# A change to a kernel

A Trainium2 kernel in raw Bass. Each change is traced through the code before it is run; then its result is given, and at the end why.

## The kernel

This version passes the check below. Parts that the changes do not touch are left out, as marked.

~~~python
from contextlib import ExitStack
import concourse.bass as bass
from concourse import mybir
P = 128
D = 128
DE = 16
FO = 64
IN_WORDS = 20
W_IN, DST_IN = 16, 17
# ... lines 10 to 16 stand in the diff
EPS = 1e-5
def up(a, b):
    return (a + b - 1) // b * b
def wait(eng, s, value):
    if not isinstance(value, int) or value > 0:
        eng.wait_ge(s, value)
def looped(eng, steps, body):
    body(0)
    with eng.Fori(1, steps) as i:
        body(i)
def looped_to_last(eng, steps, body):
    body(0)
    with eng.Fori(1, steps - 1) as i:
# ... lines 30 to 43 stand in the diff
    STEPS = C // COLS
    HW = NB // 4 * COLS
    assert HW <= 512 and NB % 8 == 0 and C % (2 * COLS) == 0 and CHUNKS % RING == 0 and NB < STEPS
    recs = nc.dram_tensor("recs", [SLOTS, WORDS], f32).ap()
    dst_tab = nc.dram_tensor("dst_tab", [NB * P, 3 * D], bf16).ap()
    node_dr = nc.dram_tensor("node_dr", [NB * P, 2 * D], f32).ap()
    blk_dr = nc.dram_tensor("blk_dr", [GC * P], i32).ap()
    hop_tab = nc.dram_tensor("hop_tab", [NB * P, 2 * FO], f32).ap()
    x1_dr = nc.dram_tensor("x1_dr", [NB * P, D], f32).ap()
    hop2_tab = nc.dram_tensor("hop2_tab", [NB * P, FO + 1], f32).ap()
    ctx = ExitStack()
    with ctx:
        def sb(name, shape, dt=f32, stack=ctx):
            return stack.enter_context(nc.sbuf_tensor(name, shape, dt))
        def sem(name):
            return ctx.enter_context(nc.semaphore(name))
        big_a = sb("big_a", [P, NB, 3 * D // 2])
        big_b = sb("big_b", [P, NB, D])
        src_tab = big_a[:, :, :].bitcast(bf16).rearrange("p b (s f) -> p b s f", s=3)
        ident = sb("ident", [P, P])
        iota_n = sb("iota_n", [P, P])
        eps = sb("eps", [P, 1])
        blk_row = sb("blk_row", [1, GC * P], i32)
        def tile_blocks(eng, first, n):
            _, blocks = nc.values_load_multi_w_load_instructions(
                blk_row[0:1, bass.ds(first, n)], engines=[eng.engine], min_val=0, max_val=NB - 1,
                skip_runtime_bounds_check_because="the table was clamped to the blocks' numbers")
            return list(blocks)
        with ExitStack() as st:
            spare = big_b[:, :, :].rearrange("p b f -> p (b f)")
            at = [0]
            def from_spare(words):
                at[0] += words
                assert at[0] <= NB * D
                return spare[:, at[0] - words:at[0]]
            src_i = from_spare(C).bitcast(i32)
            lo = from_spare(C)
            cmp = from_spare(GC * NB).rearrange("p (c b) -> p c b", b=NB)
            base = from_spare(NB * COLS).rearrange("p (b c) -> p b c", c=COLS)
            hi = sb("hi", [P, C], bf16, stack=st)
            iota_b = sb("iota_b", [P, NB, COLS], bf16, stack=st)
# ... lines 85 to 88 left out
            hot = sb("hot", [P, 2, NB, COLS], bf16, stack=st)
            prod = sb("prod", [P, NB, COLS], stack=st)
# ... lines 91 to 109 left out
            stats = sb("stats", [P, 2, 6], stack=st)
            mv = sb("mv", [P, 2, 2], stack=st)
            sd = sb("sd", [P, 2], stack=st)
            rstd = sb("rstd", [P, 2], stack=st)
            nmr = sb("nmr", [P, 2], stack=st)
            ps = st.enter_context(nc.psum_tensor("ps1", [P, 8, 512], f32))
# ... lines 116 to 124 left out
            s_st, s_mv, s_sd, s_rs, s_nm = sem("n_stats"), sem("n_mean_var"), sem("n_std"), sem("n_rstd"), sem("n_shift")
# ... lines 126 to 145 left out
            def _(sp):
                sp.dma_start(src_i, src).then_inc(s_src, 16)
                sp.dma_start(wn[:, :], w_node).then_inc(s_w, 16)
                sp.dma_start(bn[:, :], b_node.partition_broadcast(P)).then_inc(s_w, 16)
# ... lines 150 to 153 left out
                def load(i):
                    for u in range(2):
                        wait(sp, s_built, (i * 2 + u - 1) * 4)
                        sp.dma_start(edge[:, u, :, :], e_v[:, bass.ds((i * 2 + u) * COLS, COLS), :]).then_inc(s_edge[u], 16)
# ... lines 158 to 193 left out
            def _(v):
# ... lines 195 to 208 left out
                def one_hot(n, u):
                    return v.tensor_tensor(hot[:, u, :, :], hi[:, bass.ds(n * COLS, COLS)].unsqueeze(1).to_broadcast([P, NB, COLS]),
                                           iota_b[:, :, :], ALU.is_equal)
# ... lines 212 to 235 left out
                def rank(i):
                    for u in range(2):
# ... lines 238 to 251 left out
                        v.tensor_copy(rec[:, u, :, LO_AT:LO_AT + 1], lo[:, bass.ds(n * COLS, COLS)].unsqueeze(2)).then_inc(s_built, 1)
                        v.wait_ge(s_rank, n + 1)
                        v.tensor_tensor(prod[:, :, :].rearrange("p (g b) c -> p g (b c)", g=4), hot[:, u, :, :].rearrange("p (g b) c -> p g (b c)", g=4),
                                        ps[:, 0:4, 0:HW], ALU.mult).then_inc(s_prod, 1)
                        v.wait_ge(s_prod, n + 1)
                        v.tensor_reduce(pos_f[:, u, :], prod[:, :, :].rearrange("p b c -> p c b"), AX.X, ALU.add).then_inc(s_red, 1)
                        v.wait_ge(s_red, n + 1)
                        v.tensor_copy(pos[:, u, :], pos_f[:, u, :]).then_inc(s_pos, 1)
                def node(i):
                    v.wait_ge(s_x, i * 16 + 16)
                    for t in range(2):
                        v.bn_stats(stats[:, t, :], xn[:, t, :]).then_inc(s_st, 1)
                    v.wait_ge(s_st, i * 2 + 2)
                    v.sem_inc(s_turn_v, 1)
                    for t in range(2):
                        v.bn_aggr(mv[:, t, :], stats[:, t, :]).then_inc(s_mv, 1)
                    v.wait_ge(s_sd, i + 1)
                    v.reciprocal(rstd[:, :], sd[:, :]).then_inc(s_rs, 1)
                    v.wait_ge(s_rs, i + 1)
                    v.scalar_tensor_tensor(out=nmr[:, :], in0=mv[:, :, 0], scalar=-1.0, in1=rstd[:, :],
                                           op0=ALU.mult, op1=ALU.mult).then_inc(s_nm, 1)
                    wait(v, s_nst, i * 32)
                    v.wait_ge(s_h, i * 2 + 2)
                    v.tensor_tensor(node_st[:, :, 1, :], xn[:, :, :], h[:, :, :], ALU.add).then_inc(s_ev, 1)
                    v.wait_ge(s_mm, i + 1)
                    v.tensor_tensor(tmp[:, :, :, :].rearrange("p t s f -> p t (s f)"), ps[:, 5:7, 0:2 * D],
                                    bn[:, 0:2 * D].unsqueeze(1).to_broadcast([P, 2, 2 * D]), ALU.add).then_inc(s_ev, 1)
                    v.tensor_tensor(node_st[:, :, 0, :], ps[:, 5:7, 2 * D:3 * D],
                                    bn[:, 2 * D:3 * D].unsqueeze(1).to_broadcast([P, 2, D]), ALU.add).then_inc(s_ev, 1)
# ... lines 281 to 291 left out
            def _(act):
                act.wait_ge(s_eps, 1)
                def node(i):
                    wait(act, s_ev, i * 3)
                    act.dma_start(xn[:, :, :], x_v[:, bass.ds(i * 2, 2), :]).then_inc(s_x, 16)
                    act.wait_ge(s_mv, i * 2 + 2)
                    act.activation(sd[:, :], mv[:, :, 1], ACT.Sqrt, bias=eps[:, :]).then_inc(s_sd, 1)
                    act.wait_ge(s_nm, i + 1)
                    for t in range(2):
                        act.activation(h[:, t, :], xn[:, t, :], ACT.Relu, bias=nmr[:, t:t + 1], scale=rstd[:, t:t + 1]).then_inc(s_h, 1)
                    act.wait_ge(s_tp, i + 1)
                    act.activation(hT[:, :, :].rearrange("p a b -> p (a b)"), ps[:, 4, 0:2 * P], ACT.Copy).then_inc(s_hT, 1)
                    act.wait_ge(s_nsp, i * 10 + 10)
                    act.sem_inc(s_turn_a, 1)
                    act.wait_ge(s_ev, i * 3 + 3)
                    act.dma_start(tab_v[:, bass.ds(i * 2, 2), :], dst_st[:, :, :, :].rearrange("p t s f -> p t (s f)")).then_inc(s_nst, 16)
                    act.dma_start(nod_v[:, bass.ds(i * 2, 2), :], node_st[:, :, :, :].rearrange("p t s f -> p t (s f)")).then_inc(s_nst, 16)
# ... lines 309 to 311 left out
            def _(pe):
                pe.wait_ge(s_c, 6)
                pe.wait_ge(s_id, 1)
                def quarter(u, g):
                    return hot[:, u, g * NB // 4:(g + 1) * NB // 4, :].rearrange("p b c -> p (b c)")
                for g in range(4):
                    last = pe.matmul(ps[:, g, 0:HW], ones[:, :], zero[:, :], start=True, stop=False, skip_group_check=True)
                last.then_inc(s_used, 2)
                with pe.Fori(0, STEPS // 2) as i:
                    for u in range(2):
                        pe.wait_ge(s_hot, i * 2 + u + 1)
                        for g in range(4):
                            last = pe.matmul(ps[:, g, 0:HW], ones[:, :], quarter(u, g), start=False, stop=False, skip_group_check=True)
                        last.then_inc(s_used, 1)
                pe.wait_ge(s_base, 1)
                for g in range(4):
                    pe.matmul(ps[:, g, 0:HW], ident[:, :], base[:, g * NB // 4:(g + 1) * NB // 4, :].rearrange("p b c -> p (b c)"),
                              start=True, stop=False, skip_group_check=True)
                pe.wait_ge(s_w, 32)
                def rank(i):
                    for u in range(2):
                        n = i * 2 + u
                        pe.wait_ge(s_hot2, n + 1)
                        wait(pe, s_prod, n)
                        for g in range(4):
                            pe.matmul(ps[:, g, 0:HW], rest[:, :], quarter(1 - u, g), start=False, stop=False, skip_group_check=True)
                            last = pe.matmul(ps[:, g, 0:HW], below[:, :], quarter(u, g), start=False, stop=False, skip_group_check=True)
                        last.then_inc(s_rank, 1)
                def node(i):
                    pe.wait_ge(s_h, i * 2 + 2)
                    for t in range(2):
                        last = pe.transpose(ps[:, 4, t * P:(t + 1) * P], h[:, t, :], ident[:, :])
                    last.then_inc(s_tp, 1)
                    pe.wait_ge(s_hT, i + 1)
                    wait(pe, s_ev, i * 3)
                    for t in range(2):
                        last = pe.matmul(ps[:, 5 + t, 0:3 * D], hT[:, t, :], wn[:, :], start=True, stop=True)
                    last.then_inc(s_mm, 1)
                with_nodes(pe, rank, node)
        with ExitStack() as st:
            w_f = sb("w_f", [P, 2, D], stack=st)
            w_part = sb("w_part", [P, 3, 2, D], bf16, stack=st)
            we = sb("we", [P, D], bf16, stack=st)
            w2 = sb("w2", [P, D], stack=st)
            b2 = sb("b2", [P, CH, D], bf16, stack=st)
            ones = sb("ones_l0", [P, P], bf16, stack=st)
            ident_b = sb("ident_b", [P, P], bf16, stack=st)
            rec = sb("rec_l0", [P, RING, CH, WORDS], stack=st)
            gat = sb("gat_l0", [P, RING, CH, 3, D], bf16, stack=st)
# ... lines 361 to 373 stand in the diff
            s_gat = [sem(f"e_gathered{r}") for r in range(RING)]
            s_hot, s_tp, s_cp, s_z = sem("e_hot"), sem("e_transposed"), sem("e_copied"), sem("e_pre1")
            s_hid, s_mp, s_m, s_ag, s_add = sem("e_hid"), sem("e_pre2"), sem("e_msg"), sem("e_tile_sums"), sem("e_added")
            s_turn, s_load_turn = sem("e_turn"), sem("e_load_turn")
            rec_v = recs.rearrange("(k t p) w -> k p t w", t=CH, p=P)
            ZEROED = 4 + 6 + 1
            HOTS = 5
            block = st.enter_context(nc.Block())
            @block.sync
            def _(sp):
                sp.dma_start(w_f[:, 0, :], w_edge).then_inc(s_w, 16)
                sp.dma_start(w_f[:, 1, :], e_b2.partition_broadcast(P)).then_inc(s_w, 16)
                sp.dma_start(w2[:, :], e_w2).then_inc(s_w, 16)
                def load(i, r):
                    k = i * RING + r
                    wait(sp, s_tp, k - RING + 1)
                    sp.sem_inc(s_load_turn, 1)
                    wait(sp, s_gat[r], i * (16 * CH))
                    sp.dma_start(rec[:, r, :, :], rec_v[bass.ds(k, 1), :, :, :].rearrange("k p t w -> (k p) t w")).then_inc(s_rec[r], 16)
                looped(sp, CHUNKS // RING, lambda i: [load(i, r) for r in range(RING)])
            @block.gpsimd
            def _(pool):
                def gather(i, r):
                    k = i * RING + r
                    pool.wait_ge(s_rec[r], i * 16 + 16)
                    pool.sem_inc(s_turn, 1)
                    if not isinstance(i, int) or i > 0:
                        pool.wait_ge(s_z, k - RING + 1)
                        pool.sem_inc(s_turn, 1)
                    for t in range(CH):
                        pool.indirect_dma_start(gat[:, r, t, :, :].rearrange("p s f -> p (s f)"), None, dst_tab,
                                                bass.IndirectOffsetOnAxis(ap=rec[:, r, t, DST_AT:DST_AT + 1].bitcast(i32), axis=0)).then_inc(s_gat[r], 16)
                looped(pool, CHUNKS // RING, lambda i: [gather(i, r) for r in range(RING)])
            @block.vector
            def _(v):
# ... lines 409 to 412 left out
                begun(v.memset(dup[:, :, :, :], 0.0))
                begun(v.memset(b2[:, :, :], 0.0))
                begun(v.memset(ones[:, :], 1.0))
                begun(v.tensor_copy(ident_b[:, :], ident[:, :]))
                v.wait_ge(s_zero, 4)
                def one_hot(k, i, r):
                    v.wait_ge(s_rec[r], i * 16 + 16)
                    wait(v, s_ag, k - RING + 1)
                    v.tensor_tensor(hot[:, r, :, :], rec[:, r, :, LO_AT:LO_AT + 1].to_broadcast([P, CH, P]),
                                    iota_n[:, :].unsqueeze(1).to_broadcast([P, CH, P]), ALU.is_equal).then_inc(s_hot, 1)
                    wait(v, s_tp, k - 1)
                    parts = rec[:, r, :, 0:PART_WORDS].bitcast(bf16)
                    for at, n in ((0, 3), (4, 2), (6, 1)):
                        v.tensor_copy(dup[:, r % 2, :, at * DE:(at + n) * DE], parts[:, :, 0:n * DE]).then_inc(s_hot, 1)
                    v.wait_ge(s_hot, k * HOTS + 1)
                    v.tensor_copy(hot_b[:, r % 2, :, :], hot[:, r, :, :]).then_inc(s_hot, 1)
                def add(k, r, blocks):
                    v.wait_ge(s_ag, k + 1)
                    for t in range(CH):
                        into = big_b[:, bass.ds(blocks[t], 1), :].rearrange("p a f -> p (a f)")
                        wait(v, s_add, k * CH + t)
                        v.tensor_tensor(into, into, ps[:, SUMS + r % 2, t * D:(t + 1) * D], ALU.add).then_inc(s_add, 1)
                def chunk(i):
                    first, last = isinstance(i, int) and i == 0, isinstance(i, int) and i > 0
                    skip = CH if first else 0
# ... lines 438 to 445 stand in the diff
                v.wait_ge(s_w, 48)
                for s in range(3):
                    v.tensor_copy(w_part[:, s, :, :], w_f[:, :, :]).then_inc(s_wp, 1)
                    v.wait_ge(s_wp, 2 * s + 1)
                    v.tensor_tensor(w_f[:, :, :], w_f[:, :, :], w_part[:, s, :, :], ALU.subtract).then_inc(s_wp, 1)
                    v.wait_ge(s_wp, 2 * s + 2)
                for s, (a, b) in enumerate(((0, 64), (64, 96), (96, 128))):
                    begun(v.tensor_copy(we[a:b, :], w_part[a:b, s, 0, :]))
# ... lines 454 to 467 stand in the diff
                    act.activation(msg[:, r % 2, :], ps[:, PRE2, :], ACT.Silu).then_inc(s_m, 1)
                def silu_hid(k, r):
# ... lines 470 to 482 stand in the diff
                pe.wait_ge(s_w, 48)
                pe.wait_ge(s_zero, ZEROED)
# ... lines 485 to 504 stand in the diff
                def pre2(k, r):
                    pe.wait_ge(s_hid, k + 1)
                    pe.matmul(ps[:, PRE2, :], ones[:, :], b2[:, :, :].rearrange("p t f -> p (t f)"), start=True, stop=False, skip_group_check=True)
                    for t in range(CH):
                        last = pe.matmul(ps[:, PRE2, t * D:(t + 1) * D], hid[:, r % 2, t * P:(t + 1) * P], w2[:, :], start=False, stop=True,
                                         skip_group_check=True)
                    last.then_inc(s_mp, 1)
                def sums(k, r):
                    pe.wait_ge(s_m, k + 1)
                    wait(pe, s_add, (k - 1) * CH)
                    for t in range(CH):
                        last = pe.matmul(ps[:, SUMS + r % 2, t * D:(t + 1) * D], hot[:, r, t, :], msg[:, r % 2, t * D:(t + 1) * D],
# ... lines 517 to 553 stand in the diff
            s_pe, s_t, s_u1, s_u2 = sem("u_products"), sem("u_copied"), sem("u_part"), sem("u_silu")
            s_x1, s_st, s_mv, s_rs, s_nm, s_h2, s_hop = (sem("u_x1"), sem("u_stats"), sem("u_mean_var"), sem("u_rstd"),
                                                         sem("u_shift"), sem("u_h2"), sem("u_hop"))
            s_turn2, s_sd2, s_turn_v2 = sem('u_turn'), sem('u_std'), sem('u_turn_v')
            s_xa = sem("u_x1_part")
            s_out = [sem("u_stored0"), sem("u_stored1")]
            nod_v = node_dr.rearrange("(b p) f -> p b f", p=P)
            x1_v = x1_dr.rearrange("(b p) f -> p b f", p=P)
# ... lines 562 to 564 left out
            def _(sp):
                sp.dma_start(wu[:, :], w_update).then_inc(s_w, 16)
                sp.dma_start(bu[:, :], n_b2.partition_broadcast(P)).then_inc(s_w, 16)
                def quads(i):
                    for u in range(2):
                        wait(sp, s_x1, (i * 2 + u) - 1)
                        sp.dma_start(nd[:, u, :, :], nod_v[:, bass.ds(i * 8 + 4 * u, 4), :]).then_inc(s_nd[u], 16)
                looped(sp, NQ // 2, quads)
            @block.gpsimd
            def _(pool):
                def quads(i):
                    for u in range(2):
                        n = i * 2 + u
                        pool.wait_ge(s_x1, n + 1)
                        pool.sem_inc(s_turn2, 1)
                        pool.dma_start(x1_v[:, bass.ds(i * 8 + 4 * u, 4), :], x1[:, u, :, :]).then_inc(s_out[u], 16)
                        pool.wait_ge(s_hop, n + 1)
                        pool.sem_inc(s_turn2, 1)
                        pool.dma_start(hop_v[:, bass.ds(i * 8 + 4 * u, 4), :], hop[:, u, :, :]).then_inc(s_out[u], 16)
# ... lines 584 to 667 stand in the diff
                rec = sb(name + "_rec", [P, RING, CH, WORDS], stack=st)
                gat = sb(name + "_gat", [P, RING, CH, 2 * FO + 4], stack=st)
                hot = sb(name + "_hot", [P, RING, CH, P], stack=st)
                ps = st.enter_context(nc.psum_tensor(name + "_ps", [P, 8, 512], f32))
                s_rec = [sem(f"{name}_recs{r}") for r in range(RING)]
                s_gat = [sem(f"{name}_gathered{r}") for r in range(RING)]
                s_hot, s_ag, s_add, s_zero, s_turn = (sem(name + "_hots"), sem(name + "_group_sums"), sem(name + "_added"),
                                                      sem(name + "_zeroed"), sem(name + "_turn"))
                s_load_turn = sem(name + "_load_turn")
                rec_v = recs.rearrange("(k t p) w -> k p t w", t=CH, p=P)
                def bank(r, t):
                    return ps[:, 2 * r + t // 2, t % 2 * 256:t % 2 * 256 + cols]
                block = st.enter_context(nc.Block())
                @block.sync
                def _(sp):
                    def load(i, r):
                        k = i * RING + r
                        wait(sp, s_hot, (k - RING + 1) * CH)
                        sp.sem_inc(s_load_turn, 1)
                        wait(sp, s_gat[r], i * (16 * CH))
                        sp.dma_start(rec[:, r, :, :], rec_v[bass.ds(k, 1), :, :, :].rearrange("k p t w -> (k p) t w")).then_inc(s_rec[r], 16)
                    looped(sp, CHUNKS // RING, lambda i: [load(i, r) for r in range(RING)])
                @block.gpsimd
                def _(pool):
                    if ones_at is not None:
                        pool.memset(gat[:, :, :, ones_at:ones_at + 1], 1.0).then_inc(s_zero, 1)
                    def gather(i, r):
                        k = i * RING + r
                        pool.wait_ge(s_rec[r], i * 16 + 16)
                        pool.sem_inc(s_turn, 1)
                        if not isinstance(i, int) or i > 0:
                            pool.wait_ge(s_ag, k - RING + 1)
                            pool.sem_inc(s_turn, 1)
                        for t in range(CH):
                            pool.indirect_dma_start(gat[:, r, t, 0:width], None, table,
                                                    bass.IndirectOffsetOnAxis(ap=rec[:, r, t, DST_AT:DST_AT + 1].bitcast(i32), axis=0)).then_inc(s_gat[r], 16)
                    looped(pool, CHUNKS // RING, lambda i: [gather(i, r) for r in range(RING)])
                @block.vector
                def _(v):
                    v.memset(into_tile, 0.0).then_inc(s_zero, 1)
                    v.wait_ge(s_zero, 2 if ones_at is not None else 1)
                    def one_hot(k, i, r):
                        v.wait_ge(s_rec[r], i * 16 + 16)
                        wait(v, s_ag, k - RING + 1)
                        for t in range(CH):
                            v.tensor_scalar(hot[:, r, t, :], iota_n[:, :], rec[:, r, t, LO_AT:LO_AT + 1], rec[:, r, t, W_AT:W_AT + 1],
                                            ALU.is_equal, ALU.mult).then_inc(s_hot, 1)
                    def add(k, r, blocks):
                        v.wait_ge(s_ag, k + 1)
                        for t in range(CH):
                            into = into_tile[:, bass.ds(blocks[t], 1), :].rearrange("p a f -> p (a f)")
                            wait(v, s_add, k * CH + t)
                            v.tensor_tensor(into, into, bank(r, t), ALU.add).then_inc(s_add, 1)
                    def chunk(i):
# ... lines 722 to 732 left out
                def _(pe):
                    pe.wait_ge(s_zero, 2 if ones_at is not None else 1)
                    def sums(i, r):
                        k = i * RING + r
                        pe.wait_ge(s_hot, k * CH + CH)
                        pe.wait_ge(s_gat[r], i * (16 * CH) + 16 * CH)
                        wait(pe, s_add, (k - RING + 1) * CH)
                        for t in range(CH):
                            last = pe.matmul(bank(r, t), hot[:, r, t, :], gat[:, r, t, 0:cols], start=True, stop=True)
                        last.then_inc(s_ag, 1)
# ... lines 743 to 754 left out
        with ExitStack() as st:
# ... lines 756 to 767 left out
            s_w, s_x, s_g, s_gs, s_out = sem("o_weights"), sem("o_x1"), sem("o_gate"), sem("o_sigmoid"), sem("o_stored")
# ... lines 769 to 774 left out
            def _(sp):
                sp.dma_start(bh[:, :, :].rearrange("p a b -> p (a b)"), b_hop.partition_broadcast(P)).then_inc(s_w, 16)
                sp.dma_start(fcs[:, :, :].rearrange("p a b -> p (a b)"), fc.partition_broadcast(P)).then_inc(s_w, 16)
                sp.dma_start(bfs[:, :], bf.partition_broadcast(P)).then_inc(s_w, 16)
                def tiles(i):
                    wait(sp, s_res, i * 2)
                    sp.dma_start(xr[:, :, :], x1_v[:, bass.ds(i * BL, BL), :]).then_inc(s_x, 16)
                    sp.wait_ge(s_res, i * 2 + 2)
                    sp.dma_start(out_v[:, bass.ds(i * BL, BL), :], res[:, :, :]).then_inc(s_out, 16)
                looped(sp, NT, tiles)
                sp.wait_ge(s_out, NT * 16)
            @block.vector
            def _(v):
                v.wait_ge(s_w, 48)
                def tiles(i):
                    v.wait_ge(s_x, i * 16 + 16)
                    for hop in range(2):
# ... lines 792 to 808 left out
                        v.tensor_reduce(gate[:, :], z[:, :, :], AX.X, ALU.add).then_inc(s_g, 1)
                        v.wait_ge(s_gs, n + 1)
                        link(v.scalar_tensor_tensor(out=z[:, :, :], in0=y[:, :, :], scalar=0.0, in1=gate[:, :].unsqueeze(2).to_broadcast([P, BL, FO]),
                                                    op0=ALU.min, op1=ALU.mult))
                        v.scalar_tensor_tensor(out=z[:, :, :], in0=y[:, :, :], scalar=0.0, in1=z[:, :, :],
                                               op0=ALU.max, op1=ALU.add).then_inc(s_rows, 1)
                        v.wait_ge(s_rows, n + 1)
                        if hop == 0:
                            wait(v, s_out, i * 16)
                        v.tensor_tensor(res[:, :, hop * FO:(hop + 1) * FO], z[:, :, :], xr[:, :, hop * FO:(hop + 1) * FO],
                                        ALU.add).then_inc(s_res, 1)
                looped(v, NT, tiles)
            @block.scalar
            def _(act):
                act.wait_ge(s_w, 48)
                def tiles(i):
                    for hop in range(2):
                        act.wait_ge(s_g, i * 2 + hop + 1)
                        act.activation(gate[:, :], gate[:, :], ACT.Sigmoid, bias=bfs[:, hop:hop + 1]).then_inc(s_gs, 1)
                looped(act, NT, tiles)
def kernel(x, src, dst, edge_attr_16, edge_weight, L0_gnn_eW1, L0_gnn_eb1, L0_gnn_eW2, L0_gnn_eb2, L0_gnn_nW1,
# ... lines 830 to 835 left out
    x, src, dst, attr, weight = map(np.asarray, (x, src, dst, edge_attr_16, edge_weight))
    eW1, nW1 = np.asarray(L0_gnn_eW1), np.asarray(L0_gnn_nW1)
    n, e = x.shape[0], src.shape[0]
# ... lines 839 to 842 left out
    src_pad[:e] = src
    edges = np.zeros((P * cols, IN_WORDS), np.float32)
    edges[:e, :DE] = attr
    edges[:e, W_IN] = weight
    edges.view(np.int32)[:e, DST_IN] = dst
    row = lambda *parts: np.concatenate([np.asarray(p).reshape(-1) for p in parts])
    ins = {
        "x": x_pad, "src": src_pad.reshape(P, cols), "edges": edges,
        "w_node": np.concatenate([eW1[:D], eW1[D:2 * D], nW1[:D]], axis=1),
        "b_node": row(L0_gnn_eb1, np.zeros(D, np.float32), L0_gnn_nb1),
        "w_edge": np.tile(eW1[2 * D:], (P // DE, 1)), "e_w2": np.asarray(L0_gnn_eW2),
        "e_b2": row(L0_gnn_eb2),
        "w_update": np.concatenate([nW1[D:], np.asarray(L0_gnn_nW2), np.asarray(L1_gnn_W0), np.asarray(L1_gnn_W1)], axis=1),
        "n_b2": row(L0_gnn_nb2), "b_hop": row(L1_gnn_b0, L1_gnn_b1), "fc": row(L1_gnn_fc0, L1_gnn_fc1),
        "bf": row(L1_gnn_bf0, L1_gnn_bf1),
    }
    ins = {k: np.ascontiguousarray(v) for k, v in ins.items()}
# ... lines 860 to 865 stand in the diff
~~~

## The check

Each version is built for the chip and then run in the instruction-level simulator with its race detector on. The run must end, and the outputs must be finite and agree with the reference within bounds. A version can fail by a data race, a semaphore race, a deadlock, NaN or inf, wrong values, a read of memory that it has not written, or a refusal by the build. The simulator fills memory that was never written with NaN and refuses most reads of bytes that still belong to an earlier tile.

## Change 1, to the kernel above

~~~diff
--- before.py
+++ after.py
@@ -10,7 +10,7 @@
 WORDS = 32
 PART_WORDS = 3 * DE // 2
 W_AT, LO_AT, DST_AT = 24, 25, 26
-STACK = 8 * DE
+STACK = P
 CH = 4
 RING = 4
 COLS = 16
@@ -30,14 +30,14 @@
         body(i)
     body(steps - 1)
 def sizes(n_nodes, n_edges):
-    return up(n_nodes + 1, 8 * P) // P, up(up(n_edges, P) // P, 2 * COLS)
-def gnn(nc, x, src, edges, w_node, b_node, w_edge, e_w2, e_b2, w_update, n_b2, b_hop, fc, bf, out):
+    return up(n_nodes + P, 8 * P) // P, up(up(n_edges, P) // P, 2 * COLS)
+def gnn(nc, n_nodes, n_edges, x, src, edges, w_node, b_node, w_edge, e_w2, e_b2, w_update, n_b2, b_hop, fc, bf, out):
     f32, bf16, i32 = mybir.dt.float32, mybir.dt.bfloat16, mybir.dt.int32
     ALU, ACT, AX = mybir.AluOpType, mybir.ActivationFunctionType, mybir.AxisListType
     NB = x.shape[0] // P
     C = src.shape[1]
-    SLOTS = up(P * C + NB * (P - 1), RING * CH * P)
-    TILES = SLOTS // P
+    TILES = up((n_edges + up(n_nodes, P) // P * (P - 1)) // P, RING * CH)
+    SLOTS = TILES * P + up(P * C - n_edges, RING * CH * P)
     GC = up(TILES, P) // P
     CHUNKS = TILES // CH
     NQ = NB // 4
@@ -361,13 +361,11 @@
             dup = sb("dup", [P, 2, CH, STACK], bf16, stack=st)
             hot = sb("hot_l0", [P, RING, CH, P], stack=st)
             hot_b = sb("hot_b", [P, 2, CH, P], bf16, stack=st)
-            hotT = sb("hotT", [P, 2, CH * P], bf16, stack=st)
-            featT = sb("featT", [STACK, 2, CH * P], bf16, stack=st)
+            turned = sb("turned", [P, 2, 2, CH * P], bf16, stack=st)
             hid = sb("hid", [P, 2, CH * P], stack=st)
             msg = sb("msg", [P, 2, CH * D], stack=st)
             ps = st.enter_context(nc.psum_tensor("ps2", [P, 8, 512], f32))
-            hotT_ps = [ps[:, c, 0:256].bitcast(bf16) for c in range(2)]
-            featT_ps = [ps[:, 7, 256 * c:256 * c + 256].bitcast(bf16) for c in range(2)]
+            turned_ps = [ps[:, c, :].bitcast(bf16).rearrange("p (s e) -> p s e", s=2) for c in range(2)]
             PRE1, PRE2, SUMS = 2, 3, 4
             s_w, s_zero, s_wp = sem("e_weights"), sem("e_zeroed"), sem("e_weight_parts")
             s_rec = [sem(f"e_rec{r}") for r in range(RING)]
@@ -438,8 +436,8 @@
                     blocks = [None] * skip + tile_blocks(v, i * (RING * CH) - CH + skip, RING * CH - skip)
                     for r in range(RING):
                         k = i * RING + r
-                        if not (last and r == RING - 1):
-                            one_hot(k + 1, i + (r + 1) // RING, (r + 1) % RING)
+                        if not (last and r >= RING - 2):
+                            one_hot(k + 2, i + (r + 2) // RING, (r + 2) % RING)
                         if not (first and r == 0):
                             add(k - 1, (r - 1) % RING, blocks[r * CH:(r + 1) * CH])
                 one_hot(0, 0, 0)
@@ -454,14 +452,14 @@
                     begun(v.tensor_copy(b2[32 * s:32 * s + 1, :, :], w_part[32 * s:32 * s + 1, s, 1:2, :].to_broadcast([1, CH, D])))
                 begun(v.memset(big_b[:, :, :], 0.0))
                 v.wait_ge(s_zero, ZEROED)
+                one_hot(1, 0, 1)
                 looped_to_last(v, CHUNKS // RING, chunk)
                 add(CHUNKS - 1, RING - 1, tile_blocks(v, (CHUNKS - 1) * CH, CH))
             @block.scalar
             def _(act):
                 def copies(k, r):
                     act.wait_ge(s_tp, k + 1)
-                    act.activation(hotT[:, r % 2, :], hotT_ps[r % 2], ACT.Copy).then_inc(s_cp, 1)
-                    act.activation(featT[:, r % 2, :], featT_ps[r % 2], ACT.Copy).then_inc(s_cp, 1)
+                    act.activation(turned[:, r % 2, :, :], turned_ps[r % 2], ACT.Copy).then_inc(s_cp, 1)
                 def silu_msg(k, r):
                     act.wait_ge(s_mp, k + 1)
                     wait(act, s_ag, k - 1)
@@ -470,13 +468,16 @@
                     act.wait_ge(s_z, k + 1)
                     act.activation(hid[:, r % 2, :], ps[:, PRE1, :], ACT.Silu).then_inc(s_hid, 1)
                 def chunk(i):
+                    last = isinstance(i, int) and i > 0
                     for r in range(RING):
                         k = i * RING + r
-                        copies(k, r)
+                        if not (last and r == RING - 1):
+                            copies(k + 1, (r + 1) % RING)
                         if not (isinstance(k, int) and k == 0):
                             silu_msg(k - 1, (r - 1) % RING)
                         silu_hid(k, r)
-                looped(act, CHUNKS // RING, chunk)
+                copies(0, 0)
+                looped_to_last(act, CHUNKS // RING, chunk)
                 silu_msg(CHUNKS - 1, RING - 1)
             @block.tensor
             def _(pe):
@@ -485,20 +486,18 @@
                 def transposes(k, r):
                     pe.wait_ge(s_hot, k * HOTS + HOTS)
                     for t in range(CH):
-                        pe.transpose(hotT_ps[r % 2][:, t * P:(t + 1) * P], hot_b[:, r % 2, t, :], ident_b[:, :])
+                        pe.transpose(turned_ps[r % 2][:, 0, t * P:(t + 1) * P], hot_b[:, r % 2, t, :], ident_b[:, :])
                     for t in range(CH):
-                        last = pe.transpose(featT_ps[r % 2][:, t * P:(t + 1) * P], dup[:, r % 2, t, :], ident_b[:, :])
+                        last = pe.transpose(turned_ps[r % 2][:, 1, t * P:(t + 1) * P], dup[:, r % 2, t, :], ident_b[:, :])
                     last.then_inc(s_tp, 1)
                 def pre1(k, i, r, blocks):
-                    pe.wait_ge(s_cp, k * 2 + 2)
-                    pe.matmul(ps[:, PRE1, :], we[:, :], featT[:, r % 2, :], start=True, stop=False, skip_group_check=True)
+                    pe.wait_ge(s_cp, k + 1)
+                    pe.matmul(ps[:, PRE1, :], we[:, :], turned[:, r % 2, 1, :], start=True, stop=False, skip_group_check=True)
+                    pe.wait_ge(s_gat[r], i * (16 * CH) + 16 * CH)
                     for t in range(CH):
                         for s in range(3):
                             pe.matmul(ps[:, PRE1, t * P:(t + 1) * P], src_tab[:, bass.ds(blocks[t], 1), s, :].rearrange("p a f -> p (a f)"),
-                                      hotT[:, r % 2, t * P:(t + 1) * P], start=False, stop=False, skip_group_check=True)
-                    pe.wait_ge(s_gat[r], i * (16 * CH) + 16 * CH)
-                    for t in range(CH):
-                        for s in range(3):
+                                      turned[:, r % 2, 0, t * P:(t + 1) * P], start=False, stop=False, skip_group_check=True)
                             last = pe.matmul(ps[:, PRE1, t * P:(t + 1) * P], gat[:, r, t, s, :], ident_b[:, :],
                                              start=False, stop=(s == 2), skip_group_check=True)
                     last.then_inc(s_z, 1)
@@ -517,37 +516,40 @@
                                          start=True, stop=True)
                     last.then_inc(s_ag, 1)
                 def chunk(i):
+                    last = isinstance(i, int) and i > 0
                     blocks = tile_blocks(pe, i * (RING * CH), RING * CH)
                     for r in range(RING):
                         k = i * RING + r
                         first = isinstance(k, int) and k == 0
-                        transposes(k, r)
+                        if not (last and r == RING - 1):
+                            transposes(k + 1, (r + 1) % RING)
                         if not first:
                             pre2(k - 1, (r - 1) % RING)
                         pre1(k, i, r, blocks[r * CH:(r + 1) * CH])
                         if not first:
                             sums(k - 1, (r - 1) % RING)
-                looped(pe, CHUNKS // RING, chunk)
+                transposes(0, 0)
+                looped_to_last(pe, CHUNKS // RING, chunk)
                 pre2(CHUNKS - 1, RING - 1)
                 sums(CHUNKS - 1, RING - 1)
         with ExitStack() as st:
             wu = sb("wu", [P, 3 * D], stack=st)
             bu = sb("bu", [P, D], stack=st)
             nd = sb("nd", [P, 2, 4, 2 * D], stack=st)
-            sums0 = sb("sums0", [P, 4, D], stack=st)
-            t1 = sb("t1", [P, 4, P], stack=st)
-            u1 = sb("u1", [P, 4, D], stack=st)
-            u2 = sb("u2", [P, 4, D], stack=st)
-            t2 = sb("t2", [P, 4, P], stack=st)
+            sums0 = sb("sums0", [P, 2, 4, D], stack=st)
+            t1 = sb("t1", [P, 2, 4, P], stack=st)
+            u1 = sb("u1", [P, 2, 4, D], stack=st)
+            u2 = sb("u2", [P, 2, 4, D], stack=st)
+            t2 = sb("t2", [P, 2, 4, P], stack=st)
             x1 = sb("x1", [P, 2, 4, D], stack=st)
-            h2 = sb("h2", [P, 4, D], stack=st)
-            t3 = sb("t3", [P, 4, P], stack=st)
+            h2 = sb("h2", [P, 2, 4, D], stack=st)
+            t3 = sb("t3", [P, 2, 4, P], stack=st)
             hop = sb("hop", [P, 2, 4, D], stack=st)
-            stats = sb("stats2", [P, 4, 6], stack=st)
-            mv = sb("mv2", [P, 4, 2], stack=st)
-            sd = sb("sd2", [P, 4], stack=st)
-            rstd = sb("rstd2", [P, 4], stack=st)
-            nmr = sb("nmr2", [P, 4], stack=st)
+            stats = sb("stats2", [P, 2, 4, 6], stack=st)
+            mv = sb("mv2", [P, 2, 4, 2], stack=st)
+            sd = sb("sd2", [P, 2, 4], stack=st)
+            rstd = sb("rstd2", [P, 2, 4], stack=st)
+            nmr = sb("nmr2", [P, 2, 4], stack=st)
             ps = st.enter_context(nc.psum_tensor("ps3", [P, 8, 512], f32))
             s_w = sem("u_weights")
             s_nd = [sem("u_nodes0"), sem("u_nodes1")]
@@ -584,84 +586,105 @@
                 looped(pool, NQ // 2, quads)
                 for u in range(2):
                     pool.wait_ge(s_out[u], NQ // 2 * 32)
+            def after(i, steps, step, u):
+                return i * (2 * steps) + (2 * step + u + 1)
+            def bank(u, b):
+                return ps[:, 4 * u + b, :].rearrange("p (t f) -> p t f", t=4)
             @block.vector
             def _(v):
                 v.wait_ge(s_w, 32)
-                def quads(i):
+                def pair(i):
+                    for u in range(2):
+                        v.wait_ge(s_nd[u], i * 16 + 16)
+                        v.wait_ge(s_pe, after(i, 6, 1, u))
+                        v.tensor_tensor(u1[:, u, :, :], bank(u, 1), nd[:, u, :, 0:D], ALU.add).then_inc(s_u1, 1)
+                    for u in range(2):
+                        v.wait_ge(s_pe, after(i, 6, 3, u))
+                        wait(v, s_out[u], i * 32)
+                        v.tensor_tensor(x1[:, u, :, :], bank(u, 3), nd[:, u, :, D:2 * D], ALU.add).then_inc(s_xa, 1)
                     for u in range(2):
                         n = i * 2 + u
-                        v.wait_ge(s_nd[u], i * 16 + 16)
-                        v.wait_ge(s_pe, n * 6 + 2)
-                        v.tensor_tensor(u1[:, :, :], ps[:, 1, :].rearrange("p (t f) -> p t f", t=4), nd[:, u, :, 0:D], ALU.add).then_inc(s_u1, 1)
-                        v.wait_ge(s_pe, n * 6 + 4)
-                        wait(v, s_out[u], i * 32)
-                        v.tensor_tensor(x1[:, u, :, :], ps[:, 3, :].rearrange("p (t f) -> p t f", t=4), nd[:, u, :, D:2 * D], ALU.add).then_inc(s_xa, 1)
                         v.wait_ge(s_xa, n + 1)
                         v.tensor_tensor(x1[:, u, :, :], x1[:, u, :, :], bu[:, :].unsqueeze(1).to_broadcast([P, 4, D]), ALU.add).then_inc(s_x1, 1)
+                    for u in range(2):
+                        n = i * 2 + u
                         v.wait_ge(s_x1, n + 1)
                         for t in range(4):
-                            v.bn_stats(stats[:, t, :], x1[:, u, t, :]).then_inc(s_st, 1)
-                        v.wait_ge(s_st, n * 4 + 4)
-                        v.sem_inc(s_turn_v2, 1)
+                            v.bn_stats(stats[:, u, t, :], x1[:, u, t, :]).then_inc(s_st, 1)
+                    v.wait_ge(s_st, i * 8 + 8)
+                    v.sem_inc(s_turn_v2, 1)
+                    for u in range(2):
                         for t in range(4):
-                            v.bn_aggr(mv[:, t, :], stats[:, t, :]).then_inc(s_mv, 1)
-                        v.wait_ge(s_sd2, n + 1)
-                        v.reciprocal(rstd[:, :], sd[:, :]).then_inc(s_rs, 1)
-                        v.wait_ge(s_rs, n + 1)
-                        v.scalar_tensor_tensor(out=nmr[:, :], in0=mv[:, :, 0], scalar=-1.0, in1=rstd[:, :],
-                                               op0=ALU.mult, op1=ALU.mult).then_inc(s_nm, 1)
-                        v.wait_ge(s_pe, n * 6 + 6)
-                        v.tensor_copy(hop[:, u, :, :], ps[:, 5, :].rearrange("p (t f) -> p t f", t=4)).then_inc(s_hop, 1)
-                looped(v, NQ // 2, quads)
+                            v.bn_aggr(mv[:, u, t, :], stats[:, u, t, :]).then_inc(s_mv, 1)
+                    v.wait_ge(s_sd2, i + 1)
+                    v.reciprocal(rstd[:, :, :], sd[:, :, :]).then_inc(s_rs, 1)
+                    v.wait_ge(s_rs, i + 1)
+                    v.scalar_tensor_tensor(out=nmr[:, :, :], in0=mv[:, :, :, 0], scalar=-1.0, in1=rstd[:, :, :],
+                                           op0=ALU.mult, op1=ALU.mult).then_inc(s_nm, 1)
+                    for u in range(2):
+                        v.wait_ge(s_pe, after(i, 6, 5, u))
+                        v.tensor_copy(hop[:, u, :, :], bank(u, 1)).then_inc(s_hop, 1)
+                looped(v, NQ // 2, pair)
             @block.scalar
             def _(act):
-                def quads(i):
+                def copied(i, u, step, into, b):
+                    act.wait_ge(s_pe, after(i, 6, step, u))
+                    act.activation(into[:, u, :, :], bank(u, b), ACT.Copy).then_inc(s_t, 1)
+                def pair(i):
+                    for u in range(2):
+                        act.activation(sums0[:, u, :, :], big_b[:, bass.ds(i * 8 + 4 * u, 4), :], ACT.Copy).then_inc(s_t, 1)
+                    for u in range(2):
+                        copied(i, u, 0, t1, 0)
                     for u in range(2):
                         n = i * 2 + u
-                        act.activation(sums0[:, :, :], big_b[:, bass.ds(n * 4, 4), :], ACT.Copy).then_inc(s_t, 1)
-                        act.wait_ge(s_pe, n * 6 + 1)
-                        act.activation(t1[:, :, :].rearrange("p t n -> p (t n)"), ps[:, 0, :], ACT.Copy).then_inc(s_t, 1)
                         act.wait_ge(s_u1, n + 1)
-                        act.activation(u2[:, :, :], u1[:, :, :], ACT.Silu).then_inc(s_u2, 1)
-                        act.wait_ge(s_pe, n * 6 + 3)
-                        act.activation(t2[:, :, :].rearrange("p t n -> p (t n)"), ps[:, 2, :], ACT.Copy).then_inc(s_t, 1)
-                        act.wait_ge(s_mv, n * 4 + 4)
-                        act.activation(sd[:, :], mv[:, :, 1], ACT.Sqrt, bias=eps[:, :]).then_inc(s_sd2, 1)
-                        act.wait_ge(s_nm, n + 1)
+                        act.activation(u2[:, u, :, :], u1[:, u, :, :], ACT.Silu).then_inc(s_u2, 1)
+                    for u in range(2):
+                        copied(i, u, 2, t2, 2)
+                    act.wait_ge(s_mv, i * 8 + 8)
+                    act.activation(sd[:, :, :], mv[:, :, :, 1], ACT.Sqrt, bias=eps[:, :]).then_inc(s_sd2, 1)
+                    act.wait_ge(s_nm, i + 1)
+                    for u in range(2):
                         for t in range(4):
-                            act.activation(h2[:, t, :], x1[:, u, t, :], ACT.Relu, bias=nmr[:, t:t + 1],
-                                           scale=rstd[:, t:t + 1]).then_inc(s_h2, 1)
-                        act.wait_ge(s_pe, n * 6 + 5)
-                        act.activation(t3[:, :, :].rearrange("p t n -> p (t n)"), ps[:, 4, :], ACT.Copy).then_inc(s_t, 1)
-                looped(act, NQ // 2, quads)
+                            act.activation(h2[:, u, t, :], x1[:, u, t, :], ACT.Relu, bias=nmr[:, u, t:t + 1],
+                                           scale=rstd[:, u, t:t + 1]).then_inc(s_h2, 1)
+                    for u in range(2):
+                        copied(i, u, 4, t3, 0)
+                looped(act, NQ // 2, pair)
             @block.tensor
             def _(pe):
                 pe.wait_ge(s_w, 32)
-                def transposed(bank, rows):
+                def transposed(u, b, rows):
                     for t in range(4):
-                        last = pe.transpose(ps[:, bank, t * P:(t + 1) * P], rows(t), ident[:, :])
+                        last = pe.transpose(bank(u, b)[:, t, :], rows[:, u, t, :], ident[:, :])
                     last.then_inc(s_pe, 1)
-                def products(bank, lhsT, w):
+                def products(u, b, lhsT, w):
                     for t in range(4):
-                        last = pe.matmul(ps[:, bank, t * D:(t + 1) * D], lhsT[:, t, :], wu[:, w * D:(w + 1) * D], start=True, stop=True)
+                        last = pe.matmul(bank(u, b)[:, t, :], lhsT[:, u, t, :], wu[:, w * D:(w + 1) * D], start=True, stop=True)
                     last.then_inc(s_pe, 1)
-                def quads(i):
+                def pair(i):
+                    for u in range(2):
+                        pe.wait_ge(s_t, after(i, 4, 0, u))
+                        transposed(u, 0, sums0)
                     for u in range(2):
                         n = i * 2 + u
-                        pe.wait_ge(s_t, n * 4 + 1)
-                        transposed(0, lambda t: sums0[:, t, :])
-                        pe.wait_ge(s_t, n * 4 + 2)
-                        products(1, t1, 0)
+                        pe.wait_ge(s_t, after(i, 4, 1, u))
+                        wait(pe, s_hop, n - 1)
+                        products(u, 1, t1, 0)
+                    for u in range(2):
+                        n = i * 2 + u
                         pe.wait_ge(s_u2, n + 1)
-                        transposed(2, lambda t: u2[:, t, :])
-                        pe.wait_ge(s_t, n * 4 + 3)
-                        products(3, t2, 1)
-                        pe.wait_ge(s_h2, n * 4 + 4)
-                        transposed(4, lambda t: h2[:, t, :])
-                        pe.wait_ge(s_t, n * 4 + 4)
-                        wait(pe, s_hop, n)
-                        products(5, t3, 2)
-                looped(pe, NQ // 2, quads)
+                        transposed(u, 2, u2)
+                    for u in range(2):
+                        pe.wait_ge(s_t, after(i, 4, 2, u))
+                        products(u, 3, t2, 1)
+                    for u in range(2):
+                        pe.wait_ge(s_h2, i * 8 + 4 * u + 4)
+                        transposed(u, 0, h2)
+                    for u in range(2):
+                        pe.wait_ge(s_t, after(i, 4, 3, u))
+                        products(u, 1, t3, 2)
+                looped(pe, NQ // 2, pair)
         def hop_pass(name, table, width, ones_at, into_tile):
             cols = into_tile.shape[2]
             with ExitStack() as st:
@@ -860,6 +883,6 @@
     nc = bacc.Bacc("TRN2", target_bir_lowering=False, num_devices=1)
     args = [nc.dram_tensor("in_" + k, v.shape, mb.dt.from_np(v.dtype), kind="ExternalInput").ap() for k, v in ins.items()]
     out = nc.dram_tensor("out", (blocks * P, D), mb.dt.float32, kind="ExternalOutput").ap()
-    gnn(nc, *args, out)
+    gnn(nc, n, e, *args, out)
     r = run(nc, [{"in_" + k: v for k, v in ins.items()}], core_ids=[0])
     return r.results[0]["out"][:n]
~~~

### Trace

1. Hunks in order.
- Constants: `STACK = P`, the same number as `8 * DE`.
- `sizes` uses `n_nodes + P`. `gnn` takes `n_nodes, n_edges`. `TILES`, `SLOTS`, `GC` and `CHUNKS` change.
- Edge phase buffers: `turned` replaces `hotT` and `featT`. `turned_ps` uses all of banks 0 and 1, and bank 7 is freed.
- Vector: `one_hot` runs two chunks ahead (hot, dup, hot_b, s_hot).
- Scalar: one copy per chunk (s_cp), one chunk ahead.
- Tensor: transposes one chunk ahead, `pre1` waits s_gat earlier and interleaves its products.
- Update phase: buffers doubled by u, banks `4 * u + b`, counts through `after`.
- The call passes `n, e`.

2. Sizes. Real blocks number up(n,128)/128 = R. The sum of ceil(c_b/128) is at most floor((E + 127R)/128), so real edges fit below TILES*P if padding sits in a later block. `n_nodes + P` leaves the last block free of real nodes. The fill of `src_pad` is left out, so its target row is not visible. If it is the last row, the padding begins at or below TILES*P and spans P*C − E slots, inside SLOTS. TILES is a multiple of 16, so CHUNKS % 4 = 0, and both terms of SLOTS are multiples of 2048, so `(k t p)` still divides. GC*P ≥ TILES covers every tile_blocks read. With a middle row as target, only slack in the bound would protect; that cannot be settled from the printed lines.

3. Does `turned_ps` form a legal operand? `ps[:, c, :]` is 512 fp32, giving 1024 bf16 as [P,2,512]. Each transpose writes 128 bf16, an even unit-step run beginning at a multiple of 256 bytes, so every pair is an aligned word, as the Trainium skill's "PSUM — Partial Sum Buffer" page requires. The copy reads one 2 KiB bank into `turned[:, r % 2, :, :]`, also [P,2,512]. s=0 is hot and s=1 is features; `pre1` uses 1 with `we` and 0 with `src_tab`. These agree.

4. Is the bank free for the early transposes? PE trip k does transposes(k+1) into bank (k+1)%2, last read by copies(k-1). PE trip k-1 ran `pe.wait_ge(s_cp, k + 1)` for k-1, that is s_cp ≥ k, counting copies 0..k-1. Meanwhile copies(k) may read bank k%2, another bank. Trip 0: transposes(0) before the loop, then transposes(1) into bank 1, never used before. Trip 5 writes bank 0 after s_cp ≥ 5, which covers copies(4). The last trip skips r=3, so no chunk CHUNKS is transposed.

5. Is `turned` overwritten while PE reads it? copies(k+1) overwrites the half that pre1(k-1) read. The preceding scalar trip's silu_hid(k-1) waited s_z ≥ k, so pre1(k-1) is complete. For k=0, copies(1) fills a fresh half.

6. Vector two ahead. one_hot(k+2) overwrites dup and hot_b half k%2, read by transposes(k). Its own `wait(v, s_tp, k - 1)` becomes s_tp ≥ k+1, just enough, and it precedes the dup and hot_b writes. hot slot (k+2)%4 was read by sums(k-2); `wait(v, s_ag, k - RING + 1)` gives s_ag ≥ k-1, which is sums 0..k-2. One_hot(1) stands after the setup, needs no s_tp, and takes s_hot from 5 to 10. In the last body r=1 produces chunk CHUNKS-1 and r=2,3 are skipped.

7. Can the deeper lookahead deadlock? V trip k needs transposes(k) and sums(k-2), both in PE trip k-1 (transposes(0) before the loop). That PE trip needs one_hot(k), V trip k-2, and add(k-4), V trip k-3. Load k+2 needs s_tp ≥ k-1 and gather(k-2); gather(k-2) needs pre1(k-6). Scalar copies(k+1) needs transposes(k+1), the first act of PE trip k, whose input one_hot(k+1) came in V trip k-1. pre1(k) needs copies(k), already issued in scalar trip k-1. pre2(k-1) needs silu_hid(k-1), also trip k-1. Every edge points backward.

8. Record reuse: load(k) waits s_tp ≥ k-3, so transposes(k-4) and the one_hot feeding them are complete. Its s_gat wait covers the gather's index reads. s_rec[r] cannot rise a second round before V has passed its wait, since that load needs the transposes of the same slot.

9. `pre1`: the `we` matmul with start=True covers all 512 columns of PRE1. All later ones have start=False, so the interleaving leaves the bits set and every t gets three source and three destination products. s_gat is waited before any gat read. PRE1 itself is free because pre2(k-1) waited s_hid ≥ k.

10. Update counts. s_pe per pair: steps 0..5 give 1,2 | 3,4 | 5,6 | 7,8 | 9,10 | 11,12, and `after(i, 6, step, u)` = 12i+2·step+u+1 matches PE order. s_t: sums0 1,2; t1 3,4; t2 5,6; t3 7,8; `after(i, 4, ...)` matches. s_h2 for u: 8i+4u+4. s_st and s_mv reach 8i+8 only after both quads.

11. Update banks. Bank(u,0) is reused at step 4 after t1 was waited for at step 1, and next pair after t3 at step 5. Bank(u,1) at step 5 follows u1, since s_u2 ≥ n+1 was waited. Next pair `wait(pe, s_hop, n - 1)`: i=1,u=0 gives 1, hop(0) done; u=1 gives 2, hop(1) done. Bank(u,2) is protected by t2. Bank(u,3) is read by x1, ahead of s_h2. PE never writes a bank being read.

12. Update SBUF. u1 is rewritten after s_pe step 1 of the next pair, beyond u2's read. t1, t2, t3 rewrites wait for a later PE step, and matmuls complete in program order according to the Trainium skill's page "TensorE: Matmul & The Clock Gate". mv, rstd and nmr rewrites come after V waited step 5, which lies behind h2. x1 waits `s_out[u], i * 32`, covering the x1 and hop stores. nd reload n waits s_x1 ≥ n-1, so x1(n-2) is done. Same-engine reads of x1, stats and rstd have waits s_xa, s_x1, s_st, s_rs. nmr's mv input is held by s_sd2, behind s_mv ≥ 8i+8.

13. Pool takes x1(0), hop(0), x1(1), hop(1); V needs no pool result within a pair, only next pair, so no cycle arises.

14. Space: seven buffers grow by 2 KiB each; the phase holds about 46 KiB against about 43 KiB in the edge phase. NB is not printed, so the total cannot be formed.

15. Forecast: the riskiest accesses are dup and hot_b written two chunks ahead, closed by `wait(v, s_tp, k - 1)`, and bank(u,1) reused across pairs, closed by `wait(pe, s_hop, n - 1)`. Residual doubt rests on the unseen padding row and on NB. No fault was found, so the version is expected to pass.

Verdict before the run: it passes the check (chance of passing: 85 in 100).

### Result

The version passed the check.

## Why change 1 passed

A near version failed with a data race:

~~~text
PsumBankConflict: PSUM bank conflict (core 0): PE WRITE(ps2) and the earlier Activation READ(ps2) both use PSUM bank 7, partitions 0-31, and nothing orders them: the earlier instruction is Activation instruction #366 and engine PE is only synchronized with Activation instructions through #364.
Prior Instruction I-1852 : ACT Activation out=[dt.bfloat16@featT_set:[[1024, 128], [1, 512]]] in=[dt.bfloat16@ps2_set+7168:[[8192, 128], [1, 512]], 0, 1, 0] func=ActivationFunctionType.Copy  update:S[e_copied]++1
[cut]
~~~

From that version to this one (the hunks that bear on the fault; one other is left out):

~~~diff
--- before.py
+++ after.py
@@ -362,11 +362,9 @@
             hot = sb("hot_l0", [P, RING, CH, P], stack=st)
             hot_b = sb("hot_b", [P, 2, CH, P], bf16, stack=st)
-            hotT = sb("hotT", [P, 2, CH * P], bf16, stack=st)
-            featT = sb("featT", [STACK, 2, CH * P], bf16, stack=st)
+            turned = sb("turned", [P, 2, 2, CH * P], bf16, stack=st)
             hid = sb("hid", [P, 2, CH * P], stack=st)
             msg = sb("msg", [P, 2, CH * D], stack=st)
             ps = st.enter_context(nc.psum_tensor("ps2", [P, 8, 512], f32))
-            hotT_ps = [ps[:, c, 0:256].bitcast(bf16) for c in range(2)]
-            featT_ps = [ps[:, 7, 256 * c:256 * c + 256].bitcast(bf16) for c in range(2)]
+            turned_ps = [ps[:, c, :].bitcast(bf16).rearrange("p (s e) -> p s e", s=2) for c in range(2)]
             PRE1, PRE2, SUMS = 2, 3, 4
             s_w, s_zero, s_wp = sem("e_weights"), sem("e_zeroed"), sem("e_weight_parts")
@@ -462,6 +460,5 @@
                 def copies(k, r):
                     act.wait_ge(s_tp, k + 1)
-                    act.activation(hotT[:, r % 2, :], hotT_ps[r % 2], ACT.Copy).then_inc(s_cp, 1)
-                    act.activation(featT[:, r % 2, :], featT_ps[r % 2], ACT.Copy).then_inc(s_cp, 1)
+                    act.activation(turned[:, r % 2, :, :], turned_ps[r % 2], ACT.Copy).then_inc(s_cp, 1)
                 def silu_msg(k, r):
                     act.wait_ge(s_mp, k + 1)
@@ -490,16 +487,16 @@
                     pe.wait_ge(s_hot, k * HOTS + HOTS)
                     for t in range(CH):
-                        pe.transpose(hotT_ps[r % 2][:, t * P:(t + 1) * P], hot_b[:, r % 2, t, :], ident_b[:, :])
+                        pe.transpose(turned_ps[r % 2][:, 0, t * P:(t + 1) * P], hot_b[:, r % 2, t, :], ident_b[:, :])
                     for t in range(CH):
-                        last = pe.transpose(featT_ps[r % 2][:, t * P:(t + 1) * P], dup[:, r % 2, t, :], ident_b[:, :])
+                        last = pe.transpose(turned_ps[r % 2][:, 1, t * P:(t + 1) * P], dup[:, r % 2, t, :], ident_b[:, :])
                     last.then_inc(s_tp, 1)
                 def pre1(k, i, r, blocks):
-                    pe.wait_ge(s_cp, k * 2 + 2)
-                    pe.matmul(ps[:, PRE1, :], we[:, :], featT[:, r % 2, :], start=True, stop=False, skip_group_check=True)
+                    pe.wait_ge(s_cp, k + 1)
+                    pe.matmul(ps[:, PRE1, :], we[:, :], turned[:, r % 2, 1, :], start=True, stop=False, skip_group_check=True)
                     pe.wait_ge(s_gat[r], i * (16 * CH) + 16 * CH)
                     for t in range(CH):
                         for s in range(3):
                             pe.matmul(ps[:, PRE1, t * P:(t + 1) * P], src_tab[:, bass.ds(blocks[t], 1), s, :].rearrange("p a f -> p (a f)"),
-                                      hotT[:, r % 2, t * P:(t + 1) * P], start=False, stop=False, skip_group_check=True)
+                                      turned[:, r % 2, 0, t * P:(t + 1) * P], start=False, stop=False, skip_group_check=True)
                             last = pe.matmul(ps[:, PRE1, t * P:(t + 1) * P], gat[:, r, t, s, :], ident_b[:, :],
                                              start=False, stop=(s == 2), skip_group_check=True)
~~~

The easiest break is PE running `transposes(k + 1, (r + 1) % RING)` while Activation still drains chunk k. For k = 0 and k = 1 no wait orders those two: pre1(k-1) gives at most s_cp ≥ k, which covers copies 0..k-1 only, and no sums has run yet. From k = 2 on, sums(k-2) in PE trip k-1 has waited for silu_msg(k-2), which Activation issues after copies(k), so the two are ordered.

`turned_ps = [ps[:, c, :]...]` keeps this right: chunk k fills bank k%2 and chunk k+1 fills the other bank. The bank being rewritten was last read by copies(k-1), which that bound covers.

The near version put both parities of `featT_ps` in bank 7, at `256 * c`. Its message names an Activation read at element offset 7168, which is 7·1024 bf16, so the c=0 half. The message does not name the PE instruction, but only the feature transposes write bank 7. By the waits above, the pair that fits a c=0 read is copies(0) against transposes(1), which writes the c=1 half. The bytes are disjoint but the bank is the same. The deciding rule, one bank × 32-partition quadrant for two engines, comes from the message and from the skill's PSUM page, which reports a hardware error for it.

In the starting kernel the shared bank was safe: transposes(k) followed pre1(k-1), whose `pe.wait_ge(s_cp, k * 2 + 2)` covered both copies of k-1.

The trace in hindsight. The forecast was right. Step 4 decided it: banks alternate and s_cp ≥ k covers copies(k-1). Its remark that copies(k) may still be reading "another bank" is true only for k = 0 and k = 1; for later k it is false, since the s_m wait of sums(k-2) already covers copies(k). In those first two trips the separate bank is exactly what the near version lacked.

Step 7 is false in "V trip k needs transposes(k) and sums(k-2), both in PE trip k-1". `add(k - 1, ...)` also waits for s_ag ≥ k, hence sums(k-1), which is in PE trip k. So "Every edge points backward" is false as well. No cycle results, since that PE trip needs only one_hot(k+1) from V trip k-1 and add(k-3) from V trip k-2.

Step 2 rested on the left-out `src_pad` fill and step 14 on the unprinted NB. The pass settles both for the tested inputs.

To carry over. When PE transposes move one chunk ahead of the Activation copies, check that the two parities lie in different PSUM banks, not merely in disjoint columns, and that the last s_cp wait covers the previous reader of the bank being rewritten.
